# A change to a kernel

A Trainium2 kernel in raw Bass for eight cores. Each change is traced through the code before it is run; then its result is given, and at the end why.

## The inputs

The reference program's inputs, by name, type and shape, before any split over the cores:

~~~text
x: float32 [2, 2048, 512]
ctx_1024: float32 [2, 77, 512]
mask_SxS_ik1: int32 [2048, 2048]
mask_BxS2_ik0: int32 [2, 77]
L0_xattn_q_w: float32 [512, 512]
L0_xattn_q_b: float32 [512]
L0_xattn_k_w: float32 [512, 512]
L0_xattn_k_b: float32 [512]
L0_xattn_v_w: float32 [512, 512]
L0_xattn_v_b: float32 [512]
L0_xattn_o_w: float32 [512, 512]
L0_xattn_o_b: float32 [512]
L0_xattn_cq_w: float32 [512, 512]
L0_xattn_cq_b: float32 [512]
L0_xattn_ck_w: float32 [512, 512]
L0_xattn_ck_b: float32 [512]
L0_xattn_cv_w: float32 [512, 512]
L0_xattn_cv_b: float32 [512]
L0_xattn_co_w: float32 [512, 512]
L0_xattn_co_b: float32 [512]
L0_xattn_lin1_w: float32 [512, 2048]
L0_xattn_lin1_b: float32 [2048]
L0_xattn_lin2_w: float32 [2048, 512]
L0_xattn_lin2_b: float32 [512]
L0_xattn_ln1_g: float32 [512]
L0_xattn_ln1_b: float32 [512]
L0_xattn_ln2_g: float32 [512]
L0_xattn_ln2_b: float32 [512]
L0_xattn_ln3_g: float32 [512]
L0_xattn_ln3_b: float32 [512]
L1_xattn_Wq: float32 [512, 1024]
L1_xattn_bq: float32 [1024]
L1_xattn_Wk: float32 [512, 1024]
L1_xattn_bk: float32 [1024]
L1_xattn_Wv: float32 [512, 1024]
L1_xattn_bv: float32 [1024]
L1_xattn_Wo: float32 [1024, 512]
L1_xattn_bo: float32 [512]
L1_xattn_gamma: float32 [512]
L1_xattn_beta: float32 [512]
~~~

## The kernel

This version passes the check below. Parts that the changes do not touch are left out, as marked.

~~~python
from contextlib import ExitStack
import concourse.bass as bass
from concourse import mybir
F32 = mybir.dt.float32
F32R = mybir.dt.float32r
BF16 = mybir.dt.bfloat16
I32 = mybir.dt.int32
ALU = mybir.AluOpType
ACT = mybir.ActivationFunctionType
AX = mybir.AxisListType
CORES = 8
P = 128
B, S, D = 2, 2048, 512
SHARE = B * S // CORES
PER_BATCH = S // SHARE
T = SHARE // P
KC = D // P
# ... lines 18 to 25 left out
CTX = 77
# ... lines 27 to 34 left out
JH = P // HD0
# ... lines 36 to 42 left out
LAGS = 4, 9, 11, 12, 13, 15, 16
class Banks:
    def __init__(self, psum, ready, read):
        self.psum, self.ready, self.read = psum, ready, read
        self.at, self.fills, self.turn, self.last = {}, [0] * 8, 0, [None] * 8
    def plan(self, names, banks=None, wide=False):
# ... lines 49 to 61 left out
        bank = self.at[name][1]
        self.fills[bank] += 1
        self.last[bank] = bank, self.fills[bank]
    def pair(self, name):
        bank = self.at[name][1]
        return self.psum[:, bank:bank + 2, :]
    def bank(self, name):
        return self.psum[:, self.at[name][1], :]
    def read_of(self, name):
        return self.read[self.at[name][1]]
    def claim(self, pe, name):
        for bank, fills in self.at[name][3]:
            pe.wait_ge(self.read[bank], fills)
        return self.bank(name)
    def made(self, name):
        return self.at[name][0] + 1
    def drained(self, name):
        return self.at[name][2]
# ... lines 80 to 83 left out
class Ring:
    def __init__(self, raw, halves, loaded, hi_done, split):
        self.raw, self.halves, self.loaded, self.hi_done, self.split = raw, halves, loaded, hi_done, split
        self.units, self.index, self.pieces, self.whole = [], {}, {}, [0, 0]
# ... lines 88 to 105 left out
    def load_piece(self, sp, name, piece):
        u, n = self.index[name], KC // len(self.pieces[name])
        c = piece * n
        sp.dma_start(self.raw[u % 2][:, c:c + n, :].rearrange("p c n -> p (c n)"),
                     self.units[u][0][:, c * BANK:(c + n) * BANK]).then_inc(self.pieces[name][piece], 16)
    def split_value(self, s, c):
        return 4 * (s // 2) + c + 1
    def load(self, sp, name):
        u = self.index[name]
        if u >= 2:
            _, s, done, _ = self.units[u - 2]
            if s is None:
                sp.wait_ge(*done)
            else:
                sp.wait_ge(self.split[s % 2], self.split_value(s, 3))
        sp.dma_start(self.raw[u % 2][:, :, :].rearrange("p c n -> p (c n)"), self.units[u][0]).then_inc(
            self.loaded[u % 2], 16)
    def round(self, eng, name, parts=range(KC), copy=False):
        u = self.index[name]
        s = self.units[u][1]
        if 0 in parts and s >= 2:
            eng.wait_ge(*[x for x in self.units if x[1] == s - 2][0][2])
        for c in parts:
            self.arrived(eng, name, c)
            hi, src = self.halves[s % 2][0][:, c, :], self.raw[u % 2][:, c, :]
            if copy:
                eng.tensor_copy(hi, src).then_inc(self.hi_done[s % 2], 1)
            else:
                eng.activation(hi, src, ACT.Copy).then_inc(self.hi_done[s % 2], 1)
    def rest(self, eng, name, parts=range(KC)):
        u = self.index[name]
        s = self.units[u][1]
        for c in parts:
            eng.wait_ge(self.hi_done[s % 2], self.split_value(s, c))
            eng.tensor_tensor(self.halves[s % 2][1][:, c, :], self.raw[u % 2][:, c, :],
                              self.halves[s % 2][0][:, c, :].bitcast(F32), ALU.subtract).then_inc(
                                  self.split[s % 2], 1)
    def wait_split(self, pe, name, c):
        s = self.units[self.index[name]][1]
        pe.wait_ge(self.split[s % 2], self.split_value(s, c))
# ... lines 146 to 154 left out
class Core:
# ... lines 156 to 160 left out
        self.banks = Banks(psum, self.sem("bank_ready"), [self.sem(f"bank{b}_read") for b in range(8)])
    def sem(self, name):
        return self.ctx.enter_context(self.nc.semaphore(name))
    def keep(self, name, shape, dt=F32):
        size = 2 if dt == BF16 else 4
        for n in shape[1:]:
            size *= n
        t = self.nc.alloc_sbuf_tensor_at(name, shape, dt, offset=self.top)
        self.top += -(-size // 32) * 32
        return t
# ... lines 171 to 222 left out
def cross_order(blocks, amid, ahead=0):
    pieces = 2 * blocks
    turn, weigh, product, total, norm, flip, flipped = LAGS
# ... lines 226 to 234 left out
        for (what, part), lag in late:
# ... lines 236 to 244 left out
        self.made = k.sem("constants_made")
# ... lines 246 to 259 left out
    def sync(self, sp):
        sp.dma_start(self.columns[:, :], self.k.a["columns"]).then_inc(self.columns_in, 16)
        sp.dma_start(self.context[:, :, :].rearrange("p c n -> p (c n)"), self.k.a["context_t"]).then_inc(
            self.context_in, 16)
# ... lines 264 to 267 left out
class Choice:
    def __init__(self, k, setup):
        self.k, self.setup = k, setup
        self.mask = [k.at(f"mask{b}", kb, [P, T, KEYS], I32) for b, kb in enumerate((132, 140, 120, 120))]
        self.first = k.at("first_row", 128, [P, WIN], I32)
# ... lines 273 to 279 stand in the diff
        self.seen, self.step = k.sem("mask_seen"), k.sem("choice_step")
    def sync_row(self, sp):
        sp.dma_start(self.row[:, :], self.k.a["mask_first"].unsqueeze(0)).then_inc(self.row_in, 16)
    def sync_first(self, sp):
        sp.dma_start(self.first[:, :], self.k.a["mask_first"].partition_broadcast(P)).then_inc(self.first_in, 16)
    def sync_mask(self, sp, b):
        sp.dma_start(self.mask[b][:, :, :].rearrange("p t n -> p (t n)"),
                     self.k.a["mask_blocks"][b * P:(b + 1) * P, :]).then_inc(self.mask_in[b], 16)
    def vector_bias(self, dve):
        dve.wait_ge(self.row_in, 16)
        dve.tensor_scalar(self.bias[:, :], self.row[:, :], 0.0, -BIG, ALU.not_equal, ALU.mult).then_inc(
            self.bias_made, 1)
    def vector_look(self, dve, b):
        dve.wait_ge(self.mask_in[b], 16)
# ... lines 294 to 306 left out
    def vector_decide(self, dve):
        dve.wait_ge(self.seen, self.SEEN)
        dve.tensor_reduce(self.bad[:, 0:1], self.least[:, 0:NB], AX.X, ALU.min).then_inc(self.step, 1)
        dve.wait_ge(self.step, 1)
        dve.scalar_tensor_tensor(self.bad[:, 1:2], self.bad[:, 0:1], 0.0, self.least[:, NB:NB + 1], ALU.is_equal,
                                 ALU.add).then_inc(self.step, 1)
        dve.wait_ge(self.step, 2)
        dve.scalar_tensor_tensor(self.bad[:, 0:1], self.least[:, NB + 1:NB + 2], 0.0, self.bad[:, 1:2],
                                 ALU.not_equal, ALU.add).then_inc(self.step, 1)
    def tensor(self, pe):
        banks = self.k.banks
        out = banks.claim(pe, "verdict")
        pe.wait_ge(self.setup.made, Setup.MADE)
        pe.wait_ge(self.step, 3)
        pe.matmul(out[0:HD0, 0:2], self.setup.ones[:, :], self.bad[:, :], start=True, stop=True).then_inc(
            banks.ready, 1)
# ... lines 323 to 331 stand in the diff
        self.x_raw = k.at("own_x_t", 84, [P, KC, SHARE])
        self.x = k.halves_at("own_xt", 92, [P, KC, SHARE])
        self.wx_raw = k.at("window_x", 120, [P, KC, WIN])
        self.wx = k.halves_at("window_xt", 108, [P, KC, WIN])
# ... lines 336 to 354 left out
    def sync_v_row(self, sp):
        sp.dma_start(self.v_row[:, :], self.k.a["v_b"].partition_broadcast(P)).then_inc(self.v_row_in, 16)
    def evicted(self, sp, name):
        banks = self.k.banks
        for o in range(KC):
            sp.wait_ge(banks.read_of(f"{name}{o}"), banks.drained(f"{name}{o}"))
# ... lines 361 to 370 left out
    def sync_bias(self, sp, j):
        sp.wait_ge(self.rows_one, 2 * j + 2)
        sp.wait_ge(self.choice.bias_made, 1)
        sp.dma_start(self.keys[96:97, j, :, :].bitcast(F32),
                     self.choice.bias[:, :].unsqueeze(1).to_broadcast([1, KC, WIN])).then_inc(self.stacks_in[j], 16)
# ... lines 376 to 391 left out
    def tensor_q(self, pe):
        self.chunks(pe, "q", "q", self.x, self.x_split)
# ... lines 394 to 401 left out
        last = product(pe, out, [h[:, c, t * P:(t + 1) * P] for h in self.wx], [h[:, c, :] for h in w],
                       c == 0, c == KC - 1)
# ... lines 404 to 419 left out
    def scalar_q(self, act):
        act.wait_ge(self.setup.columns_in, 16)
        for o in range(KC):
            self.scalar_chunk(act, "q", self.q_hi, o)
# ... lines 424 to 438 left out
    def vector_q(self, dve):
        dve.wait_ge(self.setup.columns_in, 16)
        for o in range(KC):
            self.vector_chunk(dve, "q", self.q_hi, o)
# ... lines 443 to 450 left out
    def vector_v(self, dve, t):
        k = self.k
        dve.wait_ge(self.v_row_in, 16)
        dve.wait_ge(k.banks.ready, k.banks.made(f"v{t}"))
        dve.tensor_tensor(self.v[:, t, :], k.banks.bank(f"v{t}"), self.v_row[:, :], ALU.add).then_inc(
            k.banks.read_of(f"v{t}"), 1)
class Context:
    def __init__(self, k, setup, name, heads, hd, k_units, v_units, kb, row_kb, raw_kb):
# ... lines 459 to 463 left out
        self.ng = self.w // P
# ... lines 465 to 467 left out
        self.row = k.at(f"{name}_v_row", row_kb, [CTX, self.w])
        self.row_in = k.sem(f"{name}_v_row_in")
    def sync(self, sp, unit):
        sp.dma_start(self.raw[unit][:, :, :].rearrange("p c n -> p (c n)"), self.k.a["weights"][WEIGHT[unit]]).then_inc(
            self.raw_in[unit], 16)
# ... lines 473 to 478 left out
    def plan_k(self, units=None, banks=None):
        self.k.banks.plan([f"{self.name}_k{u}" for u in units or range(len(self.k_units))], banks)
    def plan_v(self, units=None, banks=None):
        self.k.banks.plan([f"{self.name}_v{u}" for u in units or range(len(self.v_units))], banks)
    def tensor_k(self, pe, units=None):
# ... lines 484 to 498 left out
    def tensor_v(self, pe, units=None):
# ... lines 500 to 507 left out
        last = pe.matmul(out[0:CTX, :], self.setup.context[:, c, :], w[:, c, :], start=c == 0, stop=c == KC - 1)
        if c == KC - 1:
            last.then_inc(k.banks.ready, 1)
    def vector_k(self, dve, units=None):
        banks = self.k.banks
# ... lines 513 to 520 left out
    def vector_v(self, dve):
        banks = self.k.banks
        dve.wait_ge(self.row_in, 16)
        for u in range(len(self.v_units)):
            name = f"{self.name}_v{u}"
            dve.wait_ge(banks.ready, banks.made(name))
            dve.tensor_tensor(self.v[:, u * BANK:(u + 1) * BANK], banks.bank(name)[0:CTX, :],
                              self.row[:, u * BANK:(u + 1) * BANK], ALU.add).then_inc(banks.read_of(name), 1)
class Attention:
    SCALE = float(HD0) ** -0.5
    def __init__(self, k, setup, proj, choice, context):
        self.k, self.setup, self.proj, self.choice, self.context = k, setup, proj, choice, context
        self.weights = [k.at(f"weights{c}", 84 + 8 * c, [P, KC, SHARE]) for c in range(WT)]
        self.both = k.at("weights_added", 108, [P, KC, SHARE])
        self.av, self.sums, self.spread = (
            k.at(n, kb, [P, SHARE]) for n, kb in (("weighed", 78), ("sum_rows", 80), ("inverse_spread", 82)))
# ... lines 537 to 543 left out
        self.hi_done, self.split = k.sem("att_hi"), k.sem("att_split")
        self.out = proj.nat["q"]
        banks = k.banks
        for what, n in attention_order():
# ... lines 548 to 572 left out
        banks, proj, ident = self.k.banks, self.proj, self.setup.ident
        for what, n in attention_order():
# ... lines 575 to 651 left out
        banks = self.k.banks
# ... lines 653 to 662 left out
    def wait_exp(self, eng, n):
        for name in (f"s{n}", f"s{n - 1}"):
            eng.wait_ge(self.k.banks.read_of(name), self.k.banks.drained(name))
    def scalar_rows(self, act, j):
        banks = self.k.banks
# ... lines 668 to 672 left out
    def scalar_send(self, act, j):
        banks = self.k.banks
        act.wait_ge(self.proj.rows_one, 2 * j + 2)
        act.wait_ge(banks.read_of(f"m{j}"), banks.drained(f"m{j}"))
        act.dma_start(self.proj.q[97:98, j, :, :].bitcast(F32).rearrange("a o n -> a (o n)"),
                      self.most_row[j % 2][:, :].bitcast(F32)).then_inc(self.rows_in[j], 16)
    def scalar_av(self, act, j):
        banks = self.k.banks
        act.wait_ge(banks.ready, banks.made(f"av{j}"))
        if j > 0:
            act.wait_ge(banks.read_of(f"i{j - 1}"), banks.drained(f"i{j - 1}"))
        act.activation(self.av[:, :], banks.bank(f"av{j}"), ACT.Copy).then_inc(banks.read_of(f"av{j}"), 1)
    def scalar_sums(self, act, j):
        banks = self.k.banks
# ... lines 687 to 690 left out
    def scalar_hi(self, act, j):
        banks = self.k.banks
# ... lines 693 to 695 left out
        if j < JH - 1:
            act.wait_ge(banks.read_of(f"i{j}"), banks.drained(f"i{j}"))
            act.activation(self.out[0][:, j, :], self.quotient[:, :], ACT.Copy).then_inc(self.hi_done, 1)
            return
        for half in range(2):
            cols = slice(half * SHARE // 2, (half + 1) * SHARE // 2)
            act.wait_ge(banks.read_of(f"i{j}"), banks.drained(f"i{j}") + half)
            act.activation(self.out[0][:, j, cols], self.quotient[:, cols], ACT.Copy).then_inc(self.hi_done, 1)
    def vector_near(self, dve, n):
        banks = self.k.banks
# ... lines 706 to 709 left out
    def vector_invert(self, dve, j):
        banks = self.k.banks
# ... lines 712 to 714 left out
        dve.wait_ge(banks.read_of(f"t{j}"), banks.drained(f"t{j}"))
        dve.tensor_copy(self.spread[:, :].rearrange("p (t o r) -> p t o r", o=KC, r=HD0),
                        self.one[:, :, :].unsqueeze(3).to_broadcast([P, T, KC, HD0])).then_inc(self.repeated, 1)
    def vector_divide(self, dve, j):
        banks = self.k.banks
        dve.wait_ge(banks.ready, banks.made(f"i{j}"))
        dve.wait_ge(banks.read_of(f"av{j}"), banks.drained(f"av{j}"))
        if j > 0:
            dve.wait_ge(self.split, j)
        if j < JH - 1:
            dve.tensor_tensor(self.quotient[:, :], self.av[:, :], banks.bank(f"i{j}"), ALU.mult).then_inc(
# ... lines 726 to 731 left out
    def lo_last(self, dve):
        j = JH - 1
        for half in range(2):
            cols = slice(half * SHARE // 2, (half + 1) * SHARE // 2)
            dve.wait_ge(self.hi_done, j + 1 + half)
            dve.tensor_tensor(self.out[1][:, j, cols], self.quotient[:, cols], self.out[0][:, j, cols].bitcast(F32),
                              ALU.subtract).then_inc(self.split, 1)
    def lo(self, eng, j):
        eng.wait_ge(self.hi_done, j + 1)
        eng.tensor_tensor(self.out[1][:, j, :], self.quotient[:, :], self.out[0][:, j, :].bitcast(F32),
                          ALU.subtract).then_inc(self.split, 1)
    def gpsimd_add(self, pool, j, o):
        banks = self.k.banks
# ... lines 745 to 749 left out
class AllKeys:
    SCALE = Attention.SCALE
    def __init__(self, k, setup, proj):
# ... lines 753 to 761 left out
        self.banks = Banks(k.banks.psum, k.sem("all_ready"), [k.sem(f"all_bank{b}_read") for b in range(8)])
        self.jobs = [("q", 0)] + [("k", b) for b in range(NB)] + [("v", b) for b in range(NB)]
        self.units = [(qt, o, j) for qt in range(T) for o in range(KC) for j in range(JH)]
# ... lines 765 to 768 left out
        self.w_in, self.x_in, self.row_in, self.mask_in = (k.sem(f"all_{n}_in") for n in ("w", "x", "v_row", "mask"))
        self.biased, self.lowest, self.exped, self.inverted, self.normed, self.hi_done = (
            k.sem(f"all_{n}") for n in ("mask_bias_made", "lowest", "exp_done", "inverted", "normed", "hi_done"))
    def sync(self, sp):
        banks, a = self.banks, self.k.a
        sp.dma_start(self.v_row[:, :], a["v_b"].partition_broadcast(P)).then_inc(self.row_in, 16)
        for n, (name, b) in enumerate(self.jobs):
            if n > 0:
                sp.wait_ge(banks.ready, banks.made(f"p{n - 1}3"))
            if b == 0:
                sp.dma_start(self.w[:, :, :].rearrange("p c n -> p (c n)"), a["weights"][WEIGHT[name]]).then_inc(
                    self.w_in, 16)
            src = a["x_t"] if name == "q" else a["x_blocks"][b * P:(b + 1) * P, :]
            sp.dma_start(self.x[:, :, :].rearrange("p c n -> p (c n)"), src).then_inc(self.x_in, 16)
        for t in range(T):
            if t > 0:
                sp.wait_ge(self.biased, t)
            sp.dma_start(self.mask[:, :, :], a["mask_blocks"].rearrange("(b p) n -> p b n", p=P)[
                :, :, t * KEYS:(t + 1) * KEYS]).then_inc(self.mask_in, 16)
    def tensor(self, pe):
        banks, ident = self.banks, self.setup.ident
# ... lines 790 to 800 left out
        for i in range(4):
            pe.wait_ge(banks.read_of(f"p{len(self.jobs) - 1}{i}"), banks.drained(f"p{len(self.jobs) - 1}{i}"))
        for n, (qt, o, j) in enumerate(self.units):
# ... lines 804 to 808 left out
            for b in range(NB):
                out = banks.claim(pe, f"t{n}_{b}")
                pe.wait_ge(self.normed, n + 1)
# ... lines 812 to 815 left out
            out = banks.claim(pe, f"o{n}")
            for b in range(NB):
                pe.wait_ge(banks.read_of(f"t{n}_{b}"), banks.drained(f"t{n}_{b}"))
            h = o * JH + j
            for c in range(S // P):
# ... lines 821 to 826 stand in the diff
            act.wait_ge(self.lowest, n + 1)
            act.activation(self.weights[:, :], self.weights[:, :], ACT.Exp, bias=self.low[:, :], scale=-1.0,
                           accum_out=self.sum[:, :]).then_inc(self.exped, 1)
            rows = slice(o * HD0, (o + 1) * HD0)
            act.wait_ge(banks.ready, banks.made(f"o{n}"))
            act.activation(self.out[0][rows, j, qt * P:(qt + 1) * P], banks.bank(f"o{n}")[rows, 0:P],
                           ACT.Copy).then_inc(self.hi_done, 1)
    def vector(self, dve):
        banks = self.banks
        dve.wait_ge(self.row_in, 16)
# ... lines 837 to 847 left out
        for n, (qt, o, j) in enumerate(self.units):
            if o == 0 and j == 0:
                dve.wait_ge(self.mask_in, 16 * (qt + 1))
# ... lines 851 to 859 left out
            for b in range(NB):
                dve.wait_ge(banks.read_of(f"s{n}_{b}"), banks.drained(f"s{n}_{b}"))
# ... lines 862 to 865 left out
            dve.tensor_scalar(self.weights[:, :], self.weights[:, :], self.inverse[:, :], None, ALU.mult).then_inc(
                self.normed, 1)
            for b in range(NB):
                dve.wait_ge(banks.ready, banks.made(f"t{n}_{b}"))
                dve.tensor_copy(self.weights_t[:, b * KT:(b + 1) * KT, :], banks.bank(f"t{n}_{b}").rearrange(
                    "p (c q) -> p c q", q=P)).then_inc(banks.read_of(f"t{n}_{b}"), 1)
            rows, cols = slice(o * HD0, (o + 1) * HD0), slice(qt * P, (qt + 1) * P)
            dve.wait_ge(self.hi_done, n + 1)
# ... lines 874 to 881 stand in the diff
        self.stats = k.stats
        self.mean_var, self.var_eps, self.rstd = k.mean_var, k.var_eps, k.rstd
        self.rows_in = k.sem(f"{name}_rows_in")
        self.biased, self.stats_done, self.var_done = (
            k.sem(f"{name}_{n}") for n in ("residual_biased", "stats_done", "variance_done"))
        self.rstd_steps, self.gained, self.normed = (
            k.sem(f"{name}_{n}") for n in ("rstd_steps", "gained", "normed"))
        self.hi_done = k.sem(f"{name}_xt_hi")
    def y(self, t):
        return f"{self.name}_y{t}"
# ... lines 892 to 895 left out
        for what, t in self.ENDS:
            self.k.banks.plan([self.y(t) if what == "y" else self.xn(t)])
    def sync_rows(self, sp):
        for row, src in zip(self.rows, ("bias", "gain", "shift")):
            sp.dma_start(row[:, :], self.k.a[f"{self.name}_{src}"].partition_broadcast(P)).then_inc(self.rows_in, 16)
    def pool_bias(self, pool, t, before=None):
# ... lines 902 to 905 left out
    def vector(self, dve, t):
        self.vector_sum(dve, t)
        self.vector_norm(dve, t)
    def vector_sum(self, dve, t):
        banks, x = self.k.banks, self.x[:, t, :]
# ... lines 911 to 913 left out
        dve.wait_ge(banks.read_of(self.y(t)), banks.drained(self.y(t)))
# ... lines 915 to 933 left out
    def turn(self, pe, t):
        banks = self.k.banks
        out = banks.claim(pe, self.xn(t))
        pe.wait_ge(self.normed, t + 1)
# ... lines 938 to 940 left out
    def scalar_turned(self, act, t):
        banks = self.k.banks
        act.wait_ge(banks.ready, banks.made(self.xn(t)))
        act.activation(self.xt[0][:, :, t * P:(t + 1) * P], banks.bank(self.xn(t)).rearrange("p (c q) -> p c q", q=P),
                       ACT.Copy).then_inc(self.hi_done, 1)
    def vector_turned(self, dve, t):
        banks = self.k.banks
        dve.wait_ge(self.hi_done, t + 1)
        dve.tensor_tensor(self.xt[1][:, :, t * P:(t + 1) * P], banks.bank(self.xn(t)).rearrange("p (c q) -> p c q", q=P),
                          self.xt[0][:, :, t * P:(t + 1) * P].bitcast(F32), ALU.subtract).then_inc(
                              banks.read_of(self.xn(t)), 1)
    def vector_all(self, dve):
        for what, t in (("norm", 0), ("norm", 1), ("turned", 0), ("norm", 2), ("turned", 1), ("norm", 3),
                        ("turned", 2), ("turned", 3)):
            if what == "norm":
                self.vector(dve, t)
            else:
                self.vector_turned(dve, t)
    def wait_turned(self, pe, tiles=range(T)):
        banks = self.k.banks
        for t in tiles:
            pe.wait_ge(banks.read_of(self.xn(t)), banks.drained(self.xn(t)))
class Join:
    def __init__(self, k, att, tail):
        self.k, self.att, self.tail = k, att, tail
        tail.plan_ends()
    def tensor(self, pe):
        k, tail = self.k, self.tail
        w = k.ring.of("o")
        pe.wait_ge(self.att.split, JH + 1)
        for what, t in tail.ENDS:
            if what == "x":
                tail.turn(pe, t)
            else:
                out = k.banks.claim(pe, tail.y(t))
                for c in range(KC):
                    if t == 0:
                        k.ring.wait_split(pe, "o", c)
                    last = product(pe, out, [h[:, c, t * P:(t + 1) * P] for h in self.att.out],
                                   [h[:, c, :] for h in w], c == 0, c == KC - 1)
                last.then_inc(k.banks.ready, 1)
class Cross:
    def __init__(self, k, setup, name, heads, hd, context, before, tail, q_units, o_units, q_kb, at, kd_kb, sc_kb,
                 pt_kb, small_kb, mask_kb=None, amid=None, filler=None):
        self.k, self.setup, self.name, self.hd, self.context = k, setup, name, hd, context
        self.before, self.tail, self.q_units, self.o_units, self.masked = before, tail, q_units, o_units, mask_kb is not None
        self.ng, self.hg = heads * hd // P, P // hd
# ... lines 988 to 992 left out
        self.att = at
# ... lines 994 to 999 left out
        self.zeroed, self.kd_hi, self.kd_split = (k.sem(f"{name}_kd_{n}") for n in ("zeroed", "hi", "split"))
        self.q_hi, self.maxed, self.negated, self.inverted, self.weighted, self.att_hi = (
            k.sem(f"{name}_{n}") for n in ("q_hi", "maxed", "negated", "inverted", "weighted", "att_hi"))
        if self.masked:
# ... lines 1004 to 1006 left out
            self.mask_in, self.mask_made = k.sem("context_mask_in"), k.sem("mask_row_made")
    def plan(self):
        banks = self.k.banks
# ... lines 1010 to 1013 left out
        for what, n in self.order():
# ... lines 1015 to 1040 left out
    def scalar_kd(self, act):
        banks = self.k.banks
        act.wait_ge(self.zeroed, 2)
        for u in range(len(self.context.k_units)):
            name = f"{self.context.name}_k{u}"
            act.wait_ge(banks.read_of(name), banks.drained(name))
        for h in range(self.hg):
            (hi, _), src = self.blocks(h)
            act.activation(hi, src, ACT.Copy).then_inc(self.kd_hi, 1)
# ... lines 1050 to 1056 left out
    def vector_mask(self, dve):
        dve.wait_ge(self.mask_in, 16)
        for h in range(4):
            dve.tensor_scalar(self.mask_row[:, h, :], self.mask_i[:, :], 0.0, -BIG, ALU.is_equal,
                              ALU.mult).then_inc(self.mask_made, 1)
# ... lines 1062 to 1074 left out
    def tensor_q(self, pe):
        for o in range(self.ng):
            if o == 2:
                self.before.turn(pe, T - 1)
            self.query(pe, o, 0)
    def tensor(self, pe):
        k, banks, name = self.k, self.k.banks, self.name
# ... lines 1082 to 1085 left out
        for what, n in self.order():
# ... lines 1087 to 1147 left out
    def scalar_q(self, act, o, half):
        banks, name = self.k.banks, f"{self.name}_q{o}_{half}"
        act.wait_ge(banks.ready, banks.made(name))
        col = COLUMN["cq" if self.name == "cross" else "q1"] + o
        cols = slice(half * SHARE // 2, (half + 1) * SHARE // 2)
        act.activation(self.q[0][:, o, cols], banks.bank(name)[:, cols], ACT.Identity,
                       bias=self.setup.columns[:, col:col + 1]).then_inc(self.q_hi, 1)
    def vector_q(self, dve, o, half):
        banks, name = self.k.banks, f"{self.name}_q{o}_{half}"
        dve.wait_ge(self.q_hi, half * self.ng + o + 1)
        col = COLUMN["cq" if self.name == "cross" else "q1"] + o
        cols = slice(half * SHARE // 2, (half + 1) * SHARE // 2)
        dve.scalar_tensor_tensor(self.q[1][:, o, cols], banks.bank(name)[:, cols], self.setup.columns[:, col:col + 1],
                                 self.q[0][:, o, cols].bitcast(F32), ALU.add, ALU.subtract).then_inc(
                                     banks.read_of(name), 1)
    def scalar(self, act):
        banks, name = self.k.banks, self.name
        for what, n in self.order(SCALAR_AHEAD):
# ... lines 1166 to 1193 left out
    def vector(self, dve, between):
        banks, name = self.k.banks, self.name
# ... lines 1196 to 1198 left out
        for what, n in self.order(VECTOR_AHEAD):
# ... lines 1200 to 1222 left out
            elif what == "weigh":
# ... lines 1224 to 1226 left out
                dve.tensor_tensor(self.att[1][:, b * KC:(b + 1) * KC, cols], banks.bank(
                    f"{name}_o{t}{b}").rearrange("p (c q) -> p c q", q=P),
                    self.att[0][:, b * KC:(b + 1) * KC, cols].bitcast(F32), ALU.subtract).then_inc(
# ... lines 1230 to 1245 left out
        for what, n in self.order():
# ... lines 1247 to 1254 left out
class Feed:
    RING = 3
    def __init__(self, k, setup, before, tail):
        self.k, self.setup, self.before, self.tail = k, setup, before, tail
        self.h = k.halves_at("hidden", 62, [P, NF, SHARE])
        self.raw = k.at("hidden_raw", 126, [P, self.RING, SHARE])
        self.hi_done, self.split, self.used = k.sem("hidden_hi"), k.sem("hidden_split"), k.sem("lin2_used")
# ... lines 1262 to 1264 left out
    def tensor_up(self, pe):
        k = self.k
        for f in range(4):
            w = k.ring.of(f"lin1_{f}")
            for first, end in ((0, T // 2), (T // 2, T)) if f == 0 else ((0, T),):
# ... lines 1270 to 1272 left out
                for oo in range(KC):
                    name = f"h{f * KC + oo}"
                    out = k.banks.claim(pe, name) if first == 0 else k.banks.bank(name)
                    for c in range(KC):
                        if oo == 0 and first == 0:
                            k.ring.wait_split(pe, f"lin1_{f}", c)
# ... lines 1279 to 1284 left out
    def tensor_down(self, pe):
        k = self.k
        for f in range(4):
            w = k.ring.of(f"lin2_{f}")
            for t in range(T):
                out = k.banks.claim(pe, self.tail.y(t)) if f == 0 else k.banks.bank(self.tail.y(t))
                for c in range(KC):
                    if t == 0:
                        k.ring.wait_split(pe, f"lin2_{f}", c)
                        pe.wait_ge(self.split, f * KC + c + 1)
# ... lines 1295 to 1302 left out
    def scalar(self, act, f):
        banks = self.k.banks
        for o in range(f * KC, (f + 1) * KC):
            bias = self.setup.columns[:, COLUMN["lin1"] + o:COLUMN["lin1"] + o + 1]
            act.wait_ge(banks.ready, banks.made(f"h{o}"))
            act.activation(self.h[0][:, o, :], banks.bank(f"h{o}"), ACT.Relu, bias=bias).then_inc(self.hi_done, 1)
            if o >= self.RING:
                act.wait_ge(self.split, o - self.RING + 1)
            act.activation(self.raw[:, o % self.RING, :], banks.bank(f"h{o}"), ACT.Relu, bias=bias).then_inc(
                banks.read_of(f"h{o}"), 1)
    def gpsimd(self, pool, between):
        banks = self.k.banks
        for o in range(NF):
            between(o)
            pool.wait_ge(self.hi_done, o + 1)
            pool.wait_ge(banks.read_of(f"h{o}"), banks.drained(f"h{o}"))
            pool.tensor_tensor(self.h[1][:, o, :], self.raw[:, o % self.RING, :], self.h[0][:, o, :].bitcast(F32),
                               ALU.subtract).then_inc(self.split, 1)
def build(nc, a, out):
    with ExitStack() as ctx:
        k = Core(nc, ctx, a, out)
        ready = k.banks.ready
        raw = [k.keep(f"weights_raw{s}", [P, KC, BANK]) for s in range(2)]
        halves = [[k.keep(f"weights_{h}{s}", [P, KC, BANK], F32R) for h in ("hi", "lo")] for s in range(2)]
        k.ring = Ring(raw, halves, *([k.sem(f"unit_{n}{s}") for s in range(2)] for n in ("loaded", "hi", "split")))
# ... lines 1328 to 1332 left out
        k.stream = k.at("stream", 16, [P, T, D])
# ... lines 1334 to 1337 left out
        c1 = Context(k, setup, "c1", H1, HD1, ["k1_0", "k1_1"], ["v1_0", "v1_1"], 30, 0,
                     {"v1_0": 116, "v1_1": 124})
        banks = k.banks
        choice = Choice(k, setup)
        proj = Projections(k, setup, choice)
        att = Attention(k, setup, proj, choice, c0)
        everywhere = AllKeys(k, setup, proj)
        tail1 = Tail(k, setup, "ln1", k.stream, rows0, xt)
        join = Join(k, att, tail1)
        tail2 = Tail(k, setup, "ln2", k.stream, rows1, xt)
        cross = Cross(k, setup, "cross", H0, HD0, c0, tail1, tail2, ["cq"], ["co"], 62, att.out, 78, 88, 98, 114,
# ... lines 1349 to 1351 left out
        tail3 = Tail(k, setup, "ln3", k.stream, rows0, xt)
        feed = Feed(k, setup, tail2, tail3)
        tail4 = Tail(k, setup, "ln4", k.stream, rows1, None)
        second = Cross(k, setup, "second", H1, HD1, c1, tail3, tail4, ["q1_0", "q1_1"], ["o1_0", "o1_1"], 62,
# ... lines 1356 to 1362 left out
        for name, split, done in (
                ("q", 1, until("q3")), ("k", 1, until("k3")), ("v", 1, until(f"v{WT - 1}")), ("o", 1, until(tail1.y(last_tile))), ("cq", 1, until("cross_q3_1")),
                ("k1_0", 0, until("c1_k0")), ("k1_1", 0, until("c1_k1")), ("co", 1, until(tail2.y(last_tile))),
                ("lin1_0", 1, until("h3")),
                *((f"lin1_{f}", 1, until(f"h{4 * f + 3}")) for f in range(1, 4)),
                *((f"lin2_{f}", 1, (feed.used, f + 1) if f < 3 else until(tail3.y(last_tile))) for f in range(4)),
                ("q1_0", 1, until("second_q3_1")), ("q1_1", 1, until("second_q7_1")),
                ("o1_0", 1, until(tail4.y(last_tile))), ("o1_1", 1, until(tail4.y(last_tile)))):
            pieces = [k.sem(f"{name}_piece{c}_in") for c in range({"q": KC, "k": 2}[name])] if name in ("q", "k") else None
            k.ring.add(name, a["weights"][WEIGHT[name]], split, done, pieces)
# ... lines 1373 to 1378 stand in the diff
                for c in range(KC):
                    proj.sync_x(sp, c)
                    ring.load_piece(sp, "q", c)
                proj.sync_wx(sp)
# ... lines 1383 to 1385 left out
                choice.sync_row(sp)
# ... lines 1387 to 1396 left out
                sp.dma_start(c0.row[:, :], a["cv_b"].partition_broadcast(CTX)).then_inc(c0.row_in, 16)
# ... lines 1398 to 1401 left out
                for j in range(2, JH):
                    if j == JH - 1:
                        sp.wait_ge(att.rows_in[0], 16)
# ... lines 1405 to 1413 left out
                choice.sync_mask(sp, 0)
                choice.sync_mask(sp, 1)
                sp.wait_ge(ready, banks.made(f"s{2 * WT * KC - 1}"))
                tail1.sync_rows(sp)
                sp.wait_ge(choice.seen, Choice.COMPARED)
                choice.sync_mask(sp, 2)
                sp.wait_ge(choice.seen, Choice.WINDOW_SEEN)
# ... lines 1421 to 1432 stand in the diff
                    proj.scalar_x(act, c)
                    ring.round(act, "q", (c,))
                proj.scalar_wx(act)
                ring.round(act, "k")
                proj.scalar_q(act)
                ring.round(act, "v")
                proj.scalar_k(act)
                att.scalar_rows(act, 0)
                att.scalar_send(act, 0)
                for s in range(SLOTS):
# ... lines 1443 to 1448 left out
                    if r == 7 and j < JH - 1:
                        att.scalar_rows(act, j + 1)
                        att.scalar_send(act, j + 1)
                    if j > 0 and r == 5:
                        att.scalar_sums(act, j - 1)
                        att.scalar_av(act, j - 1)
                    if j > 1 and r == 1:
                        att.scalar_hi(act, j - 2)
                att.scalar_hi(act, JH - 2)
# ... lines 1458 to 1463 stand in the diff
                    proj.vector_x(dve, c)
                    ring.rest(dve, "q", (c,))
                proj.vector_wx(dve)
                ring.rest(dve, "k")
                choice.vector_bias(dve)
                proj.vector_q(dve)
                ring.rest(dve, "v")
# ... lines 1471 to 1481 left out
                for s in range(SLOTS):
# ... lines 1483 to 1491 left out
                    if s == 28:
                        choice.vector_look(dve, NB - 1)
                        choice.vector_window(dve)
                    if s == 33:
                        choice.vector_differs(dve)
                    if s in (36, 37, 40):
                        choice.vector_look(dve, (36, 37, 40).index(s))
                    if s == 41:
                        choice.vector_decide(dve)
                choice.vector_other(dve)
# ... lines 1502 to 1507 stand in the diff
                for j in range(JH):
                    proj.gpsimd_rows(pool, j)
                for j in range(JH - 1):
                    for o in range(KC):
                        att.gpsimd_add(pool, j, o)
                    if j > 0:
# ... lines 1514 to 1629 stand in the diff
                    tail1.pool_rstd(pool, t)
                for t in range(T - 1):
                    tail2.pool_bias(pool, t, tail1)
                def between(what, n):
                    if what == "score" and n == 2:
                        tail2.pool_bias(pool, T - 1, tail1)
                    if what == "score" and 5 <= n < 9:
                        ring.rest(pool, "co", (n - 5,))
                    if what == "score" and n >= 10 and n % 2 == 0:
                        ring.rest(pool, "lin1_0", ((n - 10) // 2,))
# ... lines 1640 to 1642 left out
                def between(o):
                    if 1 <= o < 1 + T:
                        tail3.pool_bias(pool, o - 1, tail2)
                    if o == 6:
                        second.gpsimd_zero(pool)
                    if o == 12:
                        second.gpsimd_kd(pool)
# ... lines 1650 to 1655 left out
                def between(what, n):
                    if what == "score" and n == 2:
                        tail4.pool_bias(pool, T - 1, tail3)
                    if what == "score" and 4 <= n < 12:
                        ring.rest(pool, f"o1_{n // 4 - 1}", (n % 4,))
# ... lines 1661 to 1664 left out
def kernel(**inputs):
# ... lines 1666 to 1669 left out
    second = {n[9:]: np.asarray(v) for n, v in inputs.items() if n.startswith("L1_xattn_")}
    def rows_first(w):
        return w.reshape(-1, P, w.shape[1]).transpose(1, 0, 2).reshape(P, -1)
    units = []
# ... lines 1674 to 1690 left out
    shared.update(v_b=first["v_b"], cv_b=first["cv_b"], v1_b=second["bv"])
# ... lines 1692 to 1695 left out
        for part, row in zip(("bias", "gain", "shift"), rows):
            shared[f"{name}_{part}"] = row
    x, context = np.asarray(inputs["x"]), np.asarray(inputs["ctx_1024"])
    mask, context_mask = np.asarray(inputs["mask_SxS_ik1"]), np.asarray(inputs["mask_BxS2_ik0"])
    in_maps = []
    for core in range(CORES):
# ... lines 1702 to 1720 left out
~~~

## The check

Each version is built for the chip and then run in the instruction-level simulator with its race detector on. The run must end, and the outputs must be finite and agree with the reference within bounds. A version can fail by a data race, a semaphore race, a deadlock, NaN or inf, wrong values, a read of memory that it has not written, or a refusal by the build. The simulator fills memory that was never written with NaN and refuses most reads of bytes that still belong to an earlier tile. The race detector takes semaphore waits and drains, with what follows from them, as order. Queue order serves between TensorE's matmuls and transposes, except in the row-tile case below; on another engine it does not order a compute instruction's write after an earlier compute instruction's read, whatever the distance. It also counts as data races, when nothing orders them, two engines on one PSUM bank and 32-partition quadrant, reads included; two matmuls from different row tiles of one tiling mode into one bank and quadrant; and two Pool instructions in which different Q7 cores both read or both write the same 16 partitions, the cores being counted from each operand's start partition. A wait on an engine's compute instruction covers its earlier compute instructions. Most reads of SBUF or PSUM bytes last written under another tensor's name are refused, padding included.

## Change 1, to the kernel above

~~~diff
--- before.py
+++ after.py
@@ -273,7 +273,7 @@
         self.differs = k.at("mask_differs", 16, [P, T, WIN])
         self.row, self.bias = k.at("window_row", 78, [1, WIN], I32), k.at("window_bias", 80, [1, WIN])
         self.least, self.bad = k.keep("least_mask", [P, NB + 2]), k.keep("bad", [P, 2])
-        self.other = k.keep("other_mask", [1, 1], I32)
+        self.other = k.keep("fits_other", [1, 2], I32)
         self.mask_in = [k.sem(f"mask{b}_in") for b in range(NB)]
         self.row_in, self.first_in = k.sem("window_row_in"), k.sem("first_row_in")
         self.bias_made = k.sem("window_bias_made")
@@ -323,9 +323,15 @@
     def vector_other(self, dve):
         banks = self.k.banks
         dve.wait_ge(banks.ready, banks.made("verdict"))
-        dve.tensor_scalar(self.other[:, :], banks.bank("verdict")[0:1, 0:1], 0.0, None, ALU.is_gt).then_inc(
+        dve.tensor_scalar(self.other[:, 0:1], banks.bank("verdict")[0:1, 0:1], 0.0, None, ALU.is_le).then_inc(
+            self.step, 1)
+        dve.tensor_scalar(self.other[:, 1:2], banks.bank("verdict")[0:1, 0:1], 0.0, None, ALU.is_gt).then_inc(
             banks.read_of("verdict"), 1)
-        dve.wait_ge(banks.read_of("verdict"), banks.drained("verdict"))
+    def told(self, eng, which):
+        banks = self.k.banks
+        eng.wait_ge(self.step, 4)
+        eng.wait_ge(banks.read_of("verdict"), banks.drained("verdict"))
+        return eng.value_load(self.other[:, which:which + 1], min_val=0, max_val=1)
 class Projections:
     def __init__(self, k, setup, choice):
         self.k, self.setup, self.choice = k, setup, choice
@@ -821,6 +827,9 @@
                 last = pe.matmul(out[o * HD0:(o + 1) * HD0, 0:P], self.v[:, c, h * HD0:(h + 1) * HD0],
                                  self.weights_t[:, c, :], start=c == 0, stop=c == S // P - 1)
             last.then_inc(banks.ready, 1)
+    def wait_done(self, eng):
+        last = f"o{len(self.units) - 1}"
+        eng.wait_ge(self.banks.read_of(last), self.banks.drained(last))
     def scalar(self, act):
         banks = self.banks
         for n, (qt, o, j) in enumerate(self.units):
@@ -874,8 +883,6 @@
             dve.tensor_tensor(self.out[1][rows, j, cols], banks.bank(f"o{n}")[rows, 0:P],
                               self.out[0][rows, j, cols].bitcast(F32), ALU.subtract).then_inc(
                                   banks.read_of(f"o{n}"), 1)
-        last = f"o{len(self.units) - 1}"
-        dve.wait_ge(banks.read_of(last), banks.drained(last))
 class Tail:
     def __init__(self, k, setup, name, stream, rows, xt):
         self.k, self.setup, self.name, self.x, self.rows, self.xt = k, setup, name, stream, rows, xt
@@ -1373,6 +1380,61 @@
         ring = k.ring
         stream_in = k.sem("stream_in")
         stored = k.sem("stored")
+        def tensor_rest(pe):
+            join.tensor(pe)
+            cross.tensor_q(pe)
+            cross.tensor(pe)
+            feed.tensor_up(pe)
+            feed.tensor_down(pe)
+            second.tensor_q(pe)
+            second.tensor(pe)
+        def scalar_rest(act):
+            cross.scalar_kd(act)
+            for t in range(T):
+                tail1.scalar_turned(act, t)
+            for o in range(cross.ng):
+                cross.scalar_q(act, o, 0)
+            cross.scalar(act)
+            tail2.scalar_turned(act, T - 1)
+            ring.round(act, "lin1_1")
+            for f in range(4):
+                feed.scalar(act, f)
+                if f == 2:
+                    second.scalar_kd(act)
+                ring.round(act, f"lin1_{f + 2}" if f < 2 else f"lin2_{f - 2}")
+            ring.round(act, "lin2_2")
+            ring.round(act, "lin2_3")
+            ring.round(act, "q1_0")
+            for t in range(T):
+                if t == 2:
+                    ring.round(act, "q1_1")
+                tail3.scalar_turned(act, t)
+            for o in range(second.ng):
+                second.scalar_q(act, o, 0)
+            second.scalar(act)
+        def vector_rest(dve):
+            tail1.vector_all(dve)
+            for o in range(cross.ng):
+                cross.vector_q(dve, o, 0)
+            def between(what, n):
+                if what == "turn" and 1 <= n < 1 + KC:
+                    ring.round(dve, "co", (n - 1,), copy=True)
+                if what == "turn" and 5 <= n < 13 and n % 2 == 1:
+                    ring.round(dve, "lin1_0", ((n - 5) // 2,), copy=True)
+            cross.vector(dve, between)
+            tail2.vector_turned(dve, T - 2)
+            tail2.vector_turned(dve, T - 1)
+            c1.vector_v(dve)
+            second.vector_mask(dve)
+            for name in ("lin1_2", "lin1_3", "lin2_0", "lin2_1", "lin2_2", "lin2_3", "q1_0"):
+                ring.rest(dve, name)
+            tail3.vector_all(dve)
+            for o in range(second.ng):
+                second.vector_q(dve, o, 0)
+            def between(what, n):
+                if what == "turn" and n < 2 * KC:
+                    ring.round(dve, f"o1_{n // KC}", (n % KC,), copy=True)
+            second.vector(dve, between)
         with nc.Block() as block:
             @block.sync
             def _(sp):
@@ -1421,12 +1483,47 @@
                 sp.dma_start(k.stream[:, :, :], a["x"].rearrange("(t p) n -> p t n", p=P)).then_inc(stream_in, 16)
                 ring.load(sp, "k1_0")
                 ring.load(sp, "k1_1")
+                with sp.If(choice.told(sp, 1)):
+                    sp.wait_ge(att.split, JH + 1)
+                    everywhere.sync(sp)
+                    everywhere.wait_done(sp)
+                sp.wait_ge(ready, banks.made(f"av{JH - 1}"))
+                tail2.sync_rows(sp)
+                for name in ("co", "lin1_0", "lin1_1"):
+                    ring.load(sp, name)
+                    if name == "co":
+                        c1.sync(sp, "v1_0")
+                        c1.sync(sp, "v1_1")
+                sp.wait_ge(tail1.normed, T)
+                tail3.sync_rows(sp)
+                sp.wait_ge(ready, banks.made(tail2.y(T - 1)))
+                sp.dma_start(c1.row[:, :], a["v1_b"].partition_broadcast(CTX)).then_inc(c1.row_in, 16)
+                sp.dma_start(second.mask_i[:, :], a["context_mask"]).then_inc(second.mask_in, 16)
+                for f in range(2, 4):
+                    ring.load(sp, f"lin1_{f}")
+                sp.wait_ge(tail2.normed, T)
+                tail4.sync_rows(sp)
+                for f in range(4):
+                    ring.load(sp, f"lin2_{f}")
+                for name in ("q1_0", "q1_1", "o1_0", "o1_1"):
+                    ring.load(sp, name)
+                for t in range(T):
+                    sp.wait_ge(tail4.normed, t + 1)
+                    sp.dma_start(out[t * P:(t + 1) * P, :], k.stream[:, t, :]).then_inc(stored, 16)
+                sp.wait_ge(stored, 16 * T)
             @block.tensor
             def _(pe):
                 setup.tensor_warm(pe)
                 proj.tensor_q(pe)
                 proj.tensor_k(pe)
                 att.tensor(pe)
+                with pe.If(choice.told(pe, 0)):
+                    tensor_rest(pe)
+                with pe.Else():
+                    pe.wait_ge(att.split, JH + 1)
+                    everywhere.tensor(pe)
+                    everywhere.wait_done(pe)
+                    tensor_rest(pe)
             @block.scalar
             def _(act):
                 for c in range(KC):
@@ -1458,6 +1555,13 @@
                 att.scalar_sums(act, JH - 1)
                 att.scalar_av(act, JH - 1)
                 att.scalar_hi(act, JH - 1)
+                with act.If(choice.told(act, 0)):
+                    scalar_rest(act)
+                with act.Else():
+                    act.wait_ge(att.split, JH + 1)
+                    everywhere.scalar(act)
+                    everywhere.wait_done(act)
+                    scalar_rest(act)
             @block.vector
             def _(dve):
                 for c in range(KC):
@@ -1502,6 +1606,13 @@
                 att.vector_invert(dve, JH - 1)
                 att.vector_divide(dve, JH - 1)
                 att.lo_last(dve)
+                with dve.If(choice.told(dve, 0)):
+                    vector_rest(dve)
+                with dve.Else():
+                    dve.wait_ge(att.split, JH + 1)
+                    everywhere.vector(dve)
+                    everywhere.wait_done(dve)
+                    vector_rest(dve)
             @block.gpsimd
             def _(pool):
                 setup.gpsimd(pool)
@@ -1514,116 +1625,13 @@
                         att.lo(pool, j - 1)
                 ring.rest(pool, "o")
                 ring.rest(pool, "cq")
+                att.lo(pool, JH - 2)
                 pool.wait_ge(stream_in, 16)
                 for t in range(T):
                     tail1.pool_bias(pool, t)
-                att.lo(pool, JH - 2)
-        other = nc.values_load(choice.other[:, :], min_val=0, max_val=1)
-        with nc.If(other):
-            with nc.Block() as block:
-                @block.sync
-                def _(sp):
-                    everywhere.sync(sp)
-                @block.tensor
-                def _(pe):
-                    everywhere.tensor(pe)
-                @block.scalar
-                def _(act):
-                    everywhere.scalar(act)
-                @block.vector
-                def _(dve):
-                    everywhere.vector(dve)
-        with nc.Else():
-            with nc.Block() as block:
-                @block.gpsimd
-                def _(pool):
-                    pool.wait_ge(att.split, JH + 1)
-        with nc.Block() as block:
-            @block.sync
-            def _(sp):
-                tail2.sync_rows(sp)
-                for name in ("co", "lin1_0", "lin1_1"):
-                    ring.load(sp, name)
-                    if name == "co":
-                        c1.sync(sp, "v1_0")
-                        c1.sync(sp, "v1_1")
-                sp.wait_ge(tail1.normed, T)
-                tail3.sync_rows(sp)
-                sp.wait_ge(ready, banks.made(tail2.y(T - 1)))
-                sp.dma_start(c1.row[:, :], a["v1_b"].partition_broadcast(CTX)).then_inc(c1.row_in, 16)
-                sp.dma_start(second.mask_i[:, :], a["context_mask"]).then_inc(second.mask_in, 16)
-                for f in range(2, 4):
-                    ring.load(sp, f"lin1_{f}")
-                sp.wait_ge(tail2.normed, T)
-                tail4.sync_rows(sp)
-                for f in range(4):
-                    ring.load(sp, f"lin2_{f}")
-                for name in ("q1_0", "q1_1", "o1_0", "o1_1"):
-                    ring.load(sp, name)
-                for t in range(T):
-                    sp.wait_ge(tail4.normed, t + 1)
-                    sp.dma_start(out[t * P:(t + 1) * P, :], k.stream[:, t, :]).then_inc(stored, 16)
-                sp.wait_ge(stored, 16 * T)
-            @block.tensor
-            def _(pe):
-                join.tensor(pe)
-                cross.tensor_q(pe)
-                cross.tensor(pe)
-                feed.tensor_up(pe)
-                feed.tensor_down(pe)
-                second.tensor_q(pe)
-                second.tensor(pe)
-            @block.scalar
-            def _(act):
-                cross.scalar_kd(act)
-                for t in range(T):
-                    tail1.scalar_turned(act, t)
-                for o in range(cross.ng):
-                    cross.scalar_q(act, o, 0)
-                cross.scalar(act)
-                tail2.scalar_turned(act, T - 1)
-                ring.round(act, "lin1_1")
-                for f in range(4):
-                    feed.scalar(act, f)
-                    if f == 2:
-                        second.scalar_kd(act)
-                    ring.round(act, f"lin1_{f + 2}" if f < 2 else f"lin2_{f - 2}")
-                ring.round(act, "lin2_2")
-                ring.round(act, "lin2_3")
-                ring.round(act, "q1_0")
-                for t in range(T):
-                    if t == 2:
-                        ring.round(act, "q1_1")
-                    tail3.scalar_turned(act, t)
-                for o in range(second.ng):
-                    second.scalar_q(act, o, 0)
-                second.scalar(act)
-            @block.vector
-            def _(dve):
-                tail1.vector_all(dve)
-                for o in range(cross.ng):
-                    cross.vector_q(dve, o, 0)
-                def between(what, n):
-                    if what == "turn" and 1 <= n < 1 + KC:
-                        ring.round(dve, "co", (n - 1,), copy=True)
-                    if what == "turn" and 5 <= n < 13 and n % 2 == 1:
-                        ring.round(dve, "lin1_0", ((n - 5) // 2,), copy=True)
-                cross.vector(dve, between)
-                tail2.vector_turned(dve, T - 2)
-                tail2.vector_turned(dve, T - 1)
-                c1.vector_v(dve)
-                second.vector_mask(dve)
-                for name in ("lin1_2", "lin1_3", "lin2_0", "lin2_1", "lin2_2", "lin2_3", "q1_0"):
-                    ring.rest(dve, name)
-                tail3.vector_all(dve)
-                for o in range(second.ng):
-                    second.vector_q(dve, o, 0)
-                def between(what, n):
-                    if what == "turn" and n < 2 * KC:
-                        ring.round(dve, f"o1_{n // KC}", (n % KC,), copy=True)
-                second.vector(dve, between)
-            @block.gpsimd
-            def _(pool):
+                with pool.If(choice.told(pool, 1)):
+                    everywhere.wait_done(pool)
+                pool.wait_ge(ready, banks.made(f"av{JH - 1}"))
                 cross.gpsimd_zero(pool)
                 cross.gpsimd_kd(pool)
                 for t in range(T):
~~~

### Trace

1. The diff, in order.
- `fits_other` becomes `[1, 2]` I32, two flags in place of one.
- `vector_other`: an `is_le` flag increments `step` (3 to 4), and an `is_gt` flag increments the verdict bank's read semaphore. The trailing wait goes. New `told` waits for both and loads a register.
- New `AllKeys.wait_done(eng)`. The wait at the end of `AllKeys.vector` goes.
- The work of the third block moves into `tensor_rest`, `scalar_rest` and `vector_rest`, or into the first block for SP and Pool.
- SP, PE, ACT, DVE and Pool each get their own `If`. The three block ends between the phases vanish.
- Pool: `att.lo(pool, JH - 2)` moves before the bias work. `pool.wait_ge(ready, banks.made(f"av{JH - 1}"))` is new before `cross.gpsimd_zero`.

2. The flags. Do both columns exist before a load? `vector_decide` leaves `step` at 3. `tensor` waits for 3, then the verdict matmul increments `ready`, and only after that does DVE make `step` 4. The wait for 3 can therefore be met only by the three decide increments. `told` waits for `step >= 4` (column 0) and the read semaphore (column 1). The name and size stay inside one row: 8 bytes, padded to 32 as before. Both instructions take one PSUM input and write SBUF, which is legal for VectorE. It closes with `eng.wait_ge(self.step, 4)` and the wait after it.

3. Polarity. Column 0 is 1 when the verdict is at most 0. PE, ACT and DVE take the plain rest then, else the `AllKeys` path and the rest. SP and Pool use column 1 without an `Else`. All five agree on either value.

4. The `AllKeys` path. Do its banks and buffers start free? PE, ACT, DVE and SP wait for `att.split >= JH + 1`. Splits come from `lo` for j = 0, 1, 2 (Pool) and two from `lo_last` (DVE), five in all with JH = 4. The fifth comes from the last DVE instruction before the branch. It followed `hi_done` up to 5, so ACT's attention work is complete too. PE's `i3` was read before it. After the path, `wait_done` waits for the last `o` bank read, incremented by DVE's last instruction there. SP does the same. The new order replaces the old barrier here. The DMAs of the path were consumed by instructions which that wait covers.

5. Does moving `att.lo(pool, JH - 2)` earlier lock? It waits for `hi_done >= 3`, from `scalar_hi(act, JH - 2)`, which needs the read of `i2`, itself waiting on `split >= 2` (`dve.wait_ge(self.split, j)`). Pool has done lo(0) and lo(1) in its loop. DVE's divide for j = 3 needs `split >= 3`, now given before the stream wait. No cycle appears in the printed lines.

6. SP on the plain path. `c1.sync` writes `v1_0` at 116 and `v1_1` at 124. Earlier tenants: `mask2` and `mask3` at 120, `first_row` at 128. Their reads by `vector_look` and `vector_window` precede `vector_decide` on DVE, and `told` waits on a later increment, so they have finished. `both` at 108 holds `[P, KC, SHARE]` fp32, 4 * 512 * 4 = 8192 bytes, ending at 116. The `co` load waits for the user of unit u - 2, `k1_0`, through `done`. These close. The addresses of `rows1` are left out.

7. Pool on the plain path. After the branch it runs:
`pool.wait_ge(ready, banks.made(f"av{JH - 1}"))`
`cross.gpsimd_zero(pool)`.
Which bytes does the zeroing cover? The `Cross` signature ends `q_kb, at, kd_kb, sc_kb, pt_kb, small_kb`, and the call passes `62, att.out, 78, 88, 98, 114`. So `kd_kb` is 78, and the next buffer starts at 88. The attention buffers are `("weighed", 78), ("sum_rows", 80), ("inverse_spread", 82)`, each 512 * 4 = 2048 bytes, and `weights0` at 84. Kd's range 78 to 88 lies on all three and on the first half of `weights0`.

8. Are those tenants finished when Pool passes? The question is what `ready >= made("av3")` covers: PE instructions up to the av3 matmul. The reads of `weights0` by the av products are covered. Take `av`:
`act.wait_ge(banks.ready, banks.made(f"av{j}"))` then `act.activation(self.av[:, :], ...)`, with j = 3.
ACT's write into 78..80 starts only after the very same value that frees Pool. Next, DVE in `vector_divide` waits for `i3` and for that ACT increment, then reads `self.av`. `vector_invert(dve, 3)` writes `self.spread` at 82, which the `i3` matmul has to consume. None of these is before the av3 matmul as far as av is concerned.

9. Could another wait on Pool order it? `att.lo(pool, 2)` waits for `hi_done >= 3`, and ACT issues `scalar_hi(act, JH - 2)` before `scalar_sums(act, 3)` and `scalar_av(act, 3)`. So it covers neither of these two of j = 3. `stream_in` is a DMA. `told(pool, 1)` waits for DVE's `vector_other`, which sits directly before `vector_invert(dve, JH - 1)` and `vector_divide(dve, JH - 1)`, so it does not cover them. `everywhere.wait_done(pool)` covers them, but only when column 1 is 1. Formerly the block end, and `pool.wait_ge(att.split, JH + 1)` in the `Else` block, stood between; both are gone for Pool. The body of `gpsimd_zero` is left out, so a wait inside it cannot be seen. The passing code needed none there.

10. The effect. On the plain path Pool's write and ACT's write of `av`, and DVE's read of it, touch the same partitions and bytes with no order. The Trainium skill's overview page says that engines run in parallel and order only through semaphores, and calls unsynchronised access to one memory a real hazard. Whether values or names also break depends on timing; the missing order exists on every schedule.

11. Remaining places. `scalar_kd` waits for `zeroed >= 2`, so it follows Pool. `tensor_rest` starts with `join.tensor`, which waits for `att.split >= JH + 1`. `vector_all` waits for the tail's bank reads and comes after `lo_last` on DVE; ACT's `scalar_turned` waits for `ready` of a transpose behind join. Pool's `tail2.pool_bias` sits behind tail1 by its `before` argument. Nothing else printed fails.

12. Weighing. The flags, the `AllKeys` waits and the moved `lo` hold. The Pool zeroing at 78 is released by av3's `ready`, the same value that starts ACT's last write to `weighed` at 78. The likely report is a data race in SBUF between Pool and ACT or DVE. The remaining doubt is the hidden body of `gpsimd_zero` and the exact kd placement; a refused read of `weighed` under another name is a weaker possibility.

Verdict before the run: it fails with a data race (chance of passing: 13 in 100).

### Result

The version failed with a data race.

~~~text
RaceCondition: Single-core race (core 0)
WRITE(cross_kd_hi_151) without proper synchronization with prior op READ(sum_rows_125) which is PE instruction #398, but this WRITE is only synchronized with PE instructions through #397.
Prior Instruction I-976 :  PE Matmult wait:S[bank3_read]>=2 out=[dt.float32@psum_set+3584:[[4096, 128], [1, 128]]] in=[dt.float32@ident_71_set:[[128, 128], [1, 128]], dt.float32@sum_rows_125_set:[[512, 128], [1, 128]]] start_tensor_calc=True stop_tensor_calc=True is_transpose=True tile_size=(128, 128) tile_position=(0, 0) 
Current Instruction I-12972 :  PL Memset wait:S[bank_ready]>=112 out=[dt.float32@cross_kd_hi_151_set:[[1232, 128], [1, 1232]]] mode=Const constant=0  update:S[cross_kd_zeroed]++1
~~~

## Trying a fix

Steps 7 to 9 found it: `cross_kd_hi` at 78 covers `sum_rows` at 80, and `bank_ready>=112` reaches only PE #397, before transpose #398. Pool needs all attention finished, which `att.split >= JH + 1` proves. SP's identical guard is likely as short for `rows1`, so both change.

~~~diff
--- before.py
+++ after.py
@@ -1488,5 +1488,5 @@
                     everywhere.sync(sp)
                     everywhere.wait_done(sp)
-                sp.wait_ge(ready, banks.made(f"av{JH - 1}"))
+                sp.wait_ge(att.split, JH + 1)
                 tail2.sync_rows(sp)
                 for name in ("co", "lin1_0", "lin1_1"):
@@ -1632,5 +1632,5 @@
                 with pool.If(choice.told(pool, 1)):
                     everywhere.wait_done(pool)
-                pool.wait_ge(ready, banks.made(f"av{JH - 1}"))
+                pool.wait_ge(att.split, JH + 1)
                 cross.gpsimd_zero(pool)
                 cross.gpsimd_kd(pool)
~~~

The fifth split is DVE's last attention instruction, behind `i3` on PE and the last `hi_done` on ACT, so every tenant from 78 upward is finished. Pool gives its third split before waiting, and SP owes nothing printed to those splits, so no cycle appears. Counts and space stay unchanged. A second race from the removed block ends, in left-out addresses, is the main remaining risk; a pass is more likely. Chance of passing: 77 in 100.

The patched version passed the check.

The run confirms that the Pool wait removes the reported race; the patched version was not run on a chip. That hunk cures the fault and gives up only the start of Pool's zeroing beside the end of attention. The SP hunk guesses at the left-out address of `rows1`. Its need is not proven, and it gives up SP's loads beside the same work. The try's words "every tenant from 78 upward" reach past the printed lines: they hold for the attention buffers shown, and rest on left-out lines for any other buffer up there. No further place shows in the printed lines.

## Why change 1 failed

A wait on an engine's compute instruction covers that instruction and the engine's earlier compute instructions, never the next; the check states the first part, and the message applies the rule to PE. Before the change, block ends stood between the attention work and Pool's zeroing, with the `split` wait in the `Else` block. The change moved the zeroing out from behind them. A chip could be harmed too: the Trainium skill's overview page calls unsynchronised access to the same memory a real hazard. Whether the values break is timing, not run.

The trace in hindsight. The forecast was right; steps 7 to 9 decided it, by laying kd over the attention buffers and finding that `ready` for av3 covers no later use. Step 12 expected the report between Pool and ACT or DVE, while the message names PE as the other side; step 8 looked at `av` and the spread and did not follow the `sum_rows` read. The message prints no address, but it settles the doubt of steps 9 and 12 about kd's placement and the body of `gpsimd_zero`: kd lies on `sum_rows`, and the memset carries no wait that orders it behind the transpose. Step 11's word on `tail2.pool_bias` rested on left-out lines. Step 6 closed its list of old tenants without `window_x` at 120 and `window_xt` at 108, whose sizes depend on left-out constants; the run reported nothing there. The trace named no separate second fault; the ACT and DVE overlaps of step 8 are ordered by Pool's wait in the patched version.

To carry over. When a block end is replaced by a semaphore wait before a buffer is reused, list the last reader and writer of every old tenant of those bytes on each engine, and check that the new wait, with the waits that remain before the reuse, is ordered after all of them, not only after the matmul that it names.
